# A change to a kernel

A Trainium2 kernel in raw Bass. Each change is traced through the code before it is run; then its result is given, and at the end why.

## The kernel

This version passes the check below. Parts that the changes do not touch are left out, as marked.

~~~python
from contextlib import ExitStack, contextmanager
import concourse.bass as bass
from concourse import mybir
F32 = mybir.dt.float32
F16 = mybir.dt.float16
BF16 = mybir.dt.bfloat16
I32 = mybir.dt.int32
ALU = mybir.AluOpType
ACT = mybir.ActivationFunctionType
AX = mybir.AxisListType
RMAX = bass.bass_isa.ReduceOp.max
P = 128
# ... lines 13 to 18 stand in the diff
CG = P // W
ROWS = CG * W
GB = ROWS // CG
BATCH = 7
# ... lines 23 to 25 left out
LEAK = 0.2
FAR = 1.0e6
def graph_layers(nc, x, src, dst, edge_type, W_msg, b_msg, edge_embed, W_ih, W_hh, b_ih, b_hh,
                 fc_weight, attn, eps, out):
    N, D = x.shape
# ... lines 31 to 33 left out
    NG = -(-E // (P * GROUP))
    TILES = NG * GROUP
    QN = QUAD * NODES
    NQ = -(-N // QN)
    NTL = NQ * QUAD
    SPANS = -(-N // P)
    NPAD = NTL * NODES
    MAXB = NG * SPANS
    KW = -(-(MAXB + 1) // P)
    GC = NG - 1
    CT = GC * GROUP
    CGN = CT // CG
    NBK = -(-CT // ROWS)
    CTX = NBK * P
    LO = P - NT
    HI = -(-N // LO)
    HW = HI * W
    PW = 3 * D + NT
    XROW = PW + 1
    WIDE = max(NPAD, NTL * D, HI * ROWS, 4 * CTX)
    assert CT == CGN * CG and CGN % 2 == 0 and (2 * CG) % RING == 0 and (2 * CG) % CB == 0
    assert N + P <= NPAD + 1 and HW <= 512 and PW <= 512 and NBK <= 16 and 3 * CTX <= NTL * D
    assert N * 2203 < 2 ** 24 and all(n * 2203 >> 18 == n // LO for n in range(N))
    rows = nc.dram_tensor("rows", [NPAD, 2 * D], F32).ap()
    parts = nc.dram_tensor("parts", [NPAD, 3 * D], BF16).ap()
    first_of = nc.dram_tensor("first_of", [1, P * KW], I32).ap()
# ... lines 60 to 65 stand in the diff
            return ctx.enter_context(nc.sbuf_tensor(name, shape, dt))
        def psum(name, shape, dt, ctx):
            return ctx.enter_context(nc.psum_tensor(name, shape, dt))
        def sem(name):
            return whole.enter_context(nc.semaphore(name))
        nodes = sb("nodes", [NODES, NTL, D], F32)
        work = sb("work", [P, WIDE], F32)
        sums = sb("sums", [P, max(NPAD, 4 * CTX)], F32)
        small_rows = sb("small_rows", [P, max(NPAD, HI * D)], F32)
        counts = small_rows[0:NT, :]
        src_tab = sb("src_tab", [P, TILES], I32)
        bodies_i = sb("bodies_i", [P, 1], I32)
        trips_i = sb("trips_i", [P, 1], I32)
        skip_i = sb("skip_i", [P, 1], I32)
        iota_f = sb("iota_f", [P, P], F32)
        ident = sb("ident", [P, P], F32)
        ident_b = sb("ident_b", [P, P], BF16)
# ... lines 83 to 94 left out
        dl = sb("dl", [P, GROUP], F32)
        idx = sb("idx", [P, NC, CHUNK], I32)
        chunk_begun = sem("chunk_begun")
        @contextmanager
        def every_body(eng):
            bodies = eng.value_load(bodies_i[0:1, 0:1], min_val=1, max_val=MAXB)
            with eng.Fori(0, bodies) as k:
                yield k
        def node_of(eng, k):
            return eng.value_load(first_of[:, bass.ds(k, 1)], min_val=0, max_val=N - 1)
        def column(eng, k):
            return eng.value_load(column_of[:, bass.ds(k, 1)], min_val=0, max_val=TILES - GROUP)
# ... lines 107 to 114 left out
        with ExitStack() as ph:
# ... lines 116 to 187 left out
            turned = sem("turned0")
# ... lines 189 to 209 left out
            with nc.Block() as block:
                @block.sync
                def _(sp):
# ... lines 213 to 230 left out
                    for tab_i, edges in ((dst_i, dst), (src_tab, src), (type_i, edge_type)):
# ... lines 232 to 235 left out
                        at = full * P * GROUP
# ... lines 237 to 260 left out
                def _(pool):
# ... lines 262 to 287 left out
                def _(act):
# ... lines 289 to 330 left out
                def _(pe):
                    def turn(what):
                        for b in range(NBK):
                            t = pe.transpose(in_banks(b), what[:, b, :], ident[0:ROWS, 0:ROWS])
                        t.then_inc(turned, 1)
# ... lines 336 to 349 left out
                    for g in range(GB):
                        mm = pe.matmul(small_ps[0:ROWS, 256 + g * NBK:256 + (g + 1) * NBK],
# ... lines 352 to 361 left out
                def _(dve):
# ... lines 363 to 525 left out
        with layer0 as ph:
# ... lines 527 to 529 left out
            now = sb("now", [P, 2, 3, CG], F32, ph)
# ... lines 531 to 543 left out
            at_now = sb("at_now", [P, 1], I32, ph)
# ... lines 545 to 560 left out
            body_in = sem("body_in")
            body_begun = sem("body_begun")
# ... lines 563 to 578 left out
            with nc.Block() as block:
                @block.sync
                def _(sp):
# ... lines 582 to 587 left out
                    body, bodies, tmp = (sp.alloc_register(f"{name}_left") for name in ("body", "bodies", "tmp"))
                    sp.reg_mov(body, sp.value_load(skip_i[0:1, 0:1], min_val=1, max_val=MAXB))
                    sp.reg_mov(bodies, sp.value_load(bodies_i[0:1, 0:1], min_val=1, max_val=MAXB))
                    with every_left(sp) as k:
                        at_body = sp.snap(body, min_val=0, max_val=P * KW - 1)
                        col = column(sp, at_body)
# ... lines 594 to 611 left out
                def _(pool):
                    pool.memset(nodes[:, ft:NTL, :], 0.0).then_inc(nodes_set, 1)
                    pool.memset(sums[:, 0:NPAD], 0.0).then_inc(zeroed0, 1)
                    pool.memset(counts[:, 0:NPAD], 0.0).then_inc(zeroed0, 1)
                    with every_left(pool) as k:
                        for c in range(NC):
                            pool.wait_ge(idx_in[c], 16 * k + 16)
                            pool.sem_inc(chunk_begun, 1)
                            for i in range(CHUNK):
                                pool.indirect_dma_start(
                                    got[:, c, i, :], None, x,
                                    bass.IndirectOffsetOnAxis(ap=idx[:, c, i:i + 1], axis=0)
                                ).then_inc(gathered[c], 16)
                @block.vector
                def _(dve):
# ... lines 627 to 639 left out
                    def base_of(g):
                        return dve.value_load(base_i[:].rearrange("o b g -> o (b g)")[:, bass.ds(g, 1)],
                                              min_val=0, max_val=N - 1)
                    def make_pair(k, first):
                        for h in range(2):
# ... lines 645 to 648 left out
                            at = None if first else base_of(g - 2)
# ... lines 650 to 682 left out
                    with every_left(dve) as k:
# ... lines 684 to 687 left out
                        at = dve.value_load(at_now[0:1, 0:1], min_val=0, max_val=N - 1)
# ... lines 689 to 711 left out
                def _(act):
# ... lines 713 to 746 left out
                def _(pe):
                    def apply(g, h, b0, b1):
                        for b in range(b0, b1):
                            mm = pe.matmul(span_ps[0:ROWS, h, 0:PW], cols_sb[:, h, b, :], x_parts[:, b, 0:PW],
# ... lines 751 to 791 left out
                    with every_left(pe) as k:
                        for c in range(NC):
# ... lines 794 to 797 left out
                            for i in range(CHUNK):
# ... lines 799 to 801 left out
                                mm = pe.matmul(sum_ps[:, 0:P], got[:, c, i, :], hot[:, c % 2, i, :],
                                               start=(n == 0), stop=(n == GROUP - 1))
                            mm.then_inc(summed, 1)
        with ExitStack() as ph:
            msg = sb("msg", [P, QN], F32, ph)
            r_s = sb("r_s", [P, QN], F32, ph)
# ... lines 808 to 827 left out
            with nc.Block() as block:
                @block.tensor
                def _(pe):
# ... lines 831 to 854 left out
                def _(act):
# ... lines 856 to 861 left out
                    with act.Fori(0, NQ) as q:
# ... lines 863 to 866 left out
                        act.activation(r_s[:], r_ps[:, 0:QN], ACT.Sigmoid, bias=brz[:, 0:1]).then_inc(r_done, 1)
                        act.wait_ge(gates, 3 * q + 6)
                        act.wait_ge(y_done, 4 * q + 4)
                        act.activation(z_s[:], z_ps[:, 0:QN], ACT.Sigmoid, bias=brz[:, 1:2]).then_inc(z_done, 1)
                        act.wait_ge(pre_done, 2 * q + 4)
                        act.activation(n_s[:], t_s[:], ACT.Tanh, bias=bih[:, 2:3]).then_inc(n_done, 1)
                @block.vector
                def _(dve):
                    dve.sem_inc(pre_done, 2)
                    dve.sem_inc(y_done, 4)
                    with dve.Fori(0, NQ) as q:
# ... lines 878 to 880 left out
                        dve.scalar_tensor_tensor(out=t_s[:], in0=h_ps[:, 0:QN], scalar=bhh[:, 2:3], in1=r_s[:],
                                                 op0=ALU.add, op1=ALU.mult).then_inc(pre_done, 1)
                        dve.wait_ge(pre_done, 2 * q + 3)
                        dve.tensor_tensor(t_s[:], t_s[:], i_ps[:, 0:QN], ALU.add).then_inc(pre_done, 1)
                        dve.wait_ge(n_done, q + 1)
                        dve.wait_ge(z_done, q + 2)
                        dve.tensor_tensor(d_s[:], work[:, cols], n_s[:], ALU.subtract).then_inc(y_done, 1)
                        dve.wait_ge(y_done, 4 * q + 5)
                        dve.tensor_tensor(d_s[:], d_s[:], z_s[:], ALU.mult).then_inc(y_done, 1)
                        dve.wait_ge(y_done, 4 * q + 6)
                        dve.tensor_tensor(d_s[:], d_s[:], n_s[:], ALU.add).then_inc(y_done, 1)
                        dve.wait_ge(y_done, 4 * q + 7)
                        dve.tensor_tensor(work[:, cols], work[:, cols], d_s[:], ALU.add).then_inc(y_done, 1)
        with ExitStack() as ph:
# ... lines 895 to 901 left out
            with nc.Block() as block:
                @block.tensor
                def _(pe):
                    for q in range(NQ):
                        pe.wait_ge(y_copied, q + 1)
                        for i in range(QUAD):
                            tile = q * QUAD + i
                            pe.matmul(deg_ps[:, tile:tile + 1], counts[:, tile * NODES:(tile + 1) * NODES],
                                      ones[0:NT, :], start=True, stop=True)
                            t = pe.transpose(y_ps[:, q % 2, i, :], work[:, tile * NODES:(tile + 1) * NODES], ident[:])
                        t.then_inc(y_turned, 1)
                @block.scalar
                def _(act):
                    act.sem_inc(y_copied, 2)
                    for q in range(NQ):
                        act.wait_ge(y_turned, q + 1)
                        act.copy(nodes[:, q * QUAD:(q + 1) * QUAD, :], y_ps[:, q % 2, :, :]).then_inc(y_copied, 1)
                    act.wait_ge(spread, 1)
                    act.activation(rstd[:], rstd[:], ACT.Sqrt).then_inc(spread, 1)
                @block.vector
                def _(dve):
                    for q in range(NQ):
                        dve.wait_ge(y_copied, q + 3)
                        if q:
                            dve.wait_ge(aggr_done, QUAD * q)
                        for i in range(QUAD):
                            dve.bn_stats(stats[:, i, :], nodes[:, q * QUAD + i, :]).then_inc(stats_done, 1)
                        for i in range(QUAD):
                            dve.wait_ge(stats_done, QUAD * q + i + 1)
                            dve.bn_aggr(moments[:, q * QUAD + i, :], stats[:, i, :]).then_inc(aggr_done, 1)
                    dve.wait_ge(aggr_done, NTL)
                    dve.tensor_scalar(rstd[:], moments[:, :, 1], LN_EPS, None, ALU.add).then_inc(spread, 1)
                    dve.tensor_scalar(rdeg[:], deg_ps[:, 0:NTL], 1.0, None, ALU.max).then_inc(stats_done, 1)
                    dve.wait_ge(stats_done, NTL + 1)
# ... lines 936 to 943 stand in the diff
                    for b in range(2):
                        quad(h, b)
            if NQ % 2:
                quad(NQ // 2, 0)
        proj = work[0:NODES, 0:NTL * D].rearrange("p (t f) -> p t f", f=D)
        with ExitStack() as ph:
# ... lines 950 to 955 stand in the diff
            f_turned = sem("f_turned")
            f_copied = sem("f_copied")
            p_done = sem("p_done")
            p_copied = sem("p_copied")
# ... lines 960 to 966 stand in the diff
            with nc.Block() as block:
# ... lines 968 to 973 stand in the diff
                                                  rstd[:, t:t + 1], ALU.subtract, ALU.mult).then_inc(normed, 1)
                        if q >= 2:
                            n = q - 2
                            b, pr = n % 2, proj[:, n * QUAD:(n + 1) * QUAD, :]
                            dve.wait_ge(p_copied, n + 3)
                            dve.tensor_tensor(rest[:, b, :, :], pr, split[:, b, :, 0, :], ALU.subtract
                                              ).then_inc(cut, 1)
                            dve.wait_ge(cut, 3 * n + 1)
                            dve.tensor_copy(split[:, b, :, 1, :], rest[:, b, :, :]).then_inc(cut, 1)
                            dve.wait_ge(cut, 3 * n + 2)
                            dve.tensor_tensor(split[:, b, :, 2, :], rest[:, b, :, :], split[:, b, :, 1, :],
                                              ALU.subtract).then_inc(cut, 1)
                @block.tensor
                def _(pe):
# ... lines 988 to 993 stand in the diff
                            t = pe.transpose(f_ps[:, b, i * NODES:(i + 1) * NODES],
                                             nodes[:, q * QUAD + i, :],
                                             ident[0:NODES, 0:NODES])
# ... lines 997 to 999 left out
                        for i in range(QUAD):
                            mm = pe.matmul(p_ps[:, b, i, :], f_s[:, b, i * NODES:(i + 1) * NODES], wT[:, 1, :],
                                           start=True, stop=True)
                        mm.then_inc(p_done, 1)
                @block.scalar
                def _(act):
                    act.sem_inc(f_copied, 2)
                    act.sem_inc(p_copied, 2)
                    def copy_quad(h, b):
                        q = h * 2 + b
                        act.wait_ge(f_turned, q + 1)
                        act.wait_ge(p_done, q + 1)
                        act.copy(f_s[:, b, :], f_ps[:, b, 0:QN]).then_inc(f_copied, 1)
                        act.wait_ge(p_done, q + 3)
                        act.copy(proj[:, bass.ds(q * QUAD, QUAD), :], p_ps[:, b, :, :])
# ... lines 1015 to 1024 stand in the diff
                        q = h * 2 + b
                        t = bass.ds(q * QUAD, QUAD)
                        sp.wait_ge(normed, QUAD * q + QUAD)
                        sp.dma_start(rows_q[:, t, D:2 * D], nodes[:, t, :]).then_inc(feat_out, 16)
                        sp.wait_ge(p_copied, q + 3)
                        sp.dma_start(rows_q[:, t, 0:D], proj[:, t, :]).then_inc(proj_out, 16)
# ... lines 1031 to 1252 stand in the diff
            m_turned = sem("m_turned")
            steps = sem("steps")
            spread = sem("spread1")
            finished = sem("finished")
# ... lines 1257 to 1259 left out
            HERE = NTL * 3 // 4 // QUAD * QUAD + QUAD if NQ > 4 else NTL
            def normalise(eng, tiles, done):
                for t in tiles:
                    eng.tensor_scalar(nodes[:, t, :], nodes[:, t, :], moments[:, t, 0:1], rstd[:, t:t + 1],
                                      ALU.subtract, ALU.mult).then_inc(done, 1)
            with nc.Block() as block:
                @block.tensor
                def _(pe):
                    for q in range(NQ):
                        if q >= 2:
                            pe.wait_ge(steps, S * (q - 2) + 2)
                        for i in range(QUAD):
                            tile = q * QUAD + i
                            t = pe.transpose(m_ps[:, q % 2, i, :], sums[:, tile * NODES:(tile + 1) * NODES], ident[:])
                        t.then_inc(m_turned, 1)
                @block.scalar
                def _(act):
                    act.wait_ge(spread, 1)
                    act.activation(rstd[:], rstd[:], ACT.Sqrt).then_inc(spread, 1)
                @block.vector
                def _(dve):
                    dve.sem_inc(steps, 1)
                    for q in range(NQ):
# ... lines 1283 to 1285 left out
                        dve.tensor_tensor(mean_s[:], m_ps[:, q % 2, :, :],
                                          rdeg[:, t].unsqueeze(2).to_broadcast([NODES, QUAD, D]), ALU.mult
                                          ).then_inc(steps, 1)
                        dve.wait_ge(steps, S * q + 2)
                        dve.scalar_tensor_tensor(out=nodes[:, t, :], in0=nodes[:, t, :], scalar=c_x[:],
                                                 in1=mean_s[:], op0=ALU.mult, op1=ALU.add).then_inc(steps, 1)
# ... lines 1292 to 1297 left out
                    dve.wait_ge(steps, S * NQ + 1)
                    dve.tensor_scalar(rstd[:], moments[:, :, 1], LN_EPS, None, ALU.add).then_inc(spread, 1)
# ... lines 1300 to 1302 left out
                    dve.sem_inc(spread, 1)
                    normalise(dve, range(0, HERE), finished)
                @block.gpsimd
                def _(pool):
                    pool.wait_ge(spread, 4)
                    normalise(pool, range(HERE, NTL), finished_pool)
                @block.sync
                def _(sp):
                    n = 0
                    starts = sorted(range(0, ft, 4), key=lambda t: t - (HERE if t >= HERE else 0))
                    for at in starts:
                        m = min(4, ft - at)
                        if at >= HERE:
                            sp.wait_ge(finished_pool, at - HERE + m)
                        else:
                            sp.wait_ge(finished, at + m)
                        sp.dma_start(out[at * NODES:(at + m) * NODES, :].rearrange("(t p) f -> p t f", p=NODES),
                                     nodes[:, at:at + m, :]).then_inc(stored, 16)
# ... lines 1321 to 1346 left out
~~~

## The check

Each version is built for the chip and then run in the instruction-level simulator with its race detector on. The run must end, and the outputs must be finite and agree with the reference within bounds. A version can fail by a data race, a semaphore race, a deadlock, NaN or inf, wrong values, a read of memory that it has not written, or a refusal by the build. The simulator fills memory that was never written with NaN and refuses most reads of bytes that still belong to an earlier tile.

## Change 1, to the kernel above

~~~diff
--- before.py
+++ after.py
@@ -13,6 +13,11 @@
 CHUNK = 7
 NC = 4
 GROUP = CHUNK * NC
+STEP = 4
+NS = GROUP // STEP
+EXPAND = 5
+TURN = 6
+HALF = 3
 NODES = P
 QUAD = 4
 W = 6
@@ -60,6 +65,8 @@
     column_of = nc.dram_tensor("column_of", [1, P * KW], I32).ap()
     first_row = nc.dram_tensor("first_row", [1, P * KW], F32).ap()
     dst_rows = nc.dram_tensor("dst_rows", [P, TILES], F32).ap()
+    NBT = -(-TILES // P)
+    dst_row = nc.dram_tensor("dst_row", [1, NBT * P * P], F32).ap()
     dst_left = nc.dram_tensor("dst_left", [TILES, P], F32).ap()
     with ExitStack() as whole:
         def sb(name, shape, dt, ctx=whole):
@@ -936,8 +943,6 @@
                     dve.reciprocal(rdeg[:], rdeg[:])
                     dve.wait_ge(spread, 2)
                     dve.reciprocal(rstd[:], rstd[:])
-        first_f = sb("first_f", [P, P * KW], F32)
-        dst_f = sb("dst_f", [P, TILES], F32)
         def each_quad(eng, quad):
             if NQ > 1:
                 with eng.Fori(0, NQ // 2) as h:
@@ -950,6 +955,14 @@
             f_s = sb("f_s", [P, 2, QN], F32, ph)
             rest = sb("rest", [NODES, 2, QUAD, D], F32, ph)
             split = sb("split", [NODES, 2, QUAD, 3, D], BF16, ph)
+            dst_f = sb("dst_f", [P, TILES], F32, ph)
+            d_row = sums[:, 0:NBT * P].rearrange("p (b e) -> p b e", e=P)
+            d_ps = psum("d_ps", [P, NBT, P], F32, ph)
+            d_in = sem("d_in")
+            d_turned = sem("d_turned")
+            d_copied = sem("d_copied")
+            d_out = sem("d_out")
+            full_b, last_m = TILES // P, TILES % P
             f_ps = psum("f_ps", [P, 2, 512], F32, ph)
             p_ps = psum("p_ps", [NODES, 2, QUAD, D], F32, ph)
             normed = sem("normed")
@@ -960,7 +973,6 @@
             cut = sem("cut")
             feat_out = sem("feat_out")
             proj_out = sem("proj_out")
-            first_in = sem("first_in")
             parts_out = [sem(f"parts_out{b}") for b in range(2)]
             rows_q = rows[0:NTL * NODES, :].rearrange("(t p) f -> p t f", p=NODES)
             parts_q = parts[0:NTL * NODES, :].rearrange("(t p) (s f) -> p t s f", p=NODES, s=3)
@@ -968,6 +980,12 @@
                 @block.vector
                 def _(dve):
                     for q in range(NQ + 2):
+                        if q == min(4, NQ):
+                            dve.wait_ge(d_turned, 1)
+                            if last_m:
+                                dve.tensor_copy(d_row[0:last_m, full_b, :], d_ps[0:last_m, full_b, :]
+                                                ).then_inc(d_copied, 1)
+                            dve.tensor_copy(d_row[:, 0:full_b, :], d_ps[:, 0:full_b, :]).then_inc(d_copied, 1)
                         if q < NQ:
                             for t in range(q * QUAD, (q + 1) * QUAD):
                                 dve.tensor_scalar(nodes[:, t, :], nodes[:, t, :], moments[:, t, 0:1],
@@ -988,6 +1006,12 @@
                     pe.sem_inc(p_done, 2)
                     for q in range(NQ):
                         b = q % 2
+                        if q == min(2, NQ - 1):
+                            pe.wait_ge(d_in, 16)
+                            for j in range(NBT):
+                                m = min(P, TILES - j * P)
+                                t = pe.transpose(d_ps[0:m, j, :], dst_f[:, j * P:j * P + m], ident[:])
+                            t.then_inc(d_turned, 1)
                         pe.wait_ge(normed, QUAD * q + QUAD)
                         pe.wait_ge(f_copied, q + 1)
                         for i in range(QUAD):
@@ -1015,10 +1039,19 @@
                         act.wait_ge(parts_out[b], 16 * h + 16)
                         act.copy(split[:, b, :, 0, :], p_ps[:, b, :, :]).then_inc(p_copied, 1)
                     each_quad(act, copy_quad)
+                @block.gpsimd
+                def _(pool):
+                    pool.wait_ge(d_copied, 1 + (last_m > 0))
+                    pool.dma_start(dst_row[:, 0:full_b * P * P].rearrange("o (b p e) -> p (o b) e", p=P, e=P),
+                                   d_row[:, 0:full_b, :]).then_inc(d_out, 16)
+                    if last_m:
+                        pool.dma_start(dst_row[:, full_b * P * P:full_b * P * P + last_m * P]
+                                       .rearrange("o (p e) -> (o p) e", e=P), d_row[0:last_m, full_b, :]
+                                       ).then_inc(d_out, 16)
+                    pool.wait_ge(d_out, 16 * (1 + (last_m > 0)))
                 @block.sync
                 def _(sp):
-                    sp.dma_start(first_f[:], first_row.to_broadcast([P, P * KW])).then_inc(first_in, 16)
-                    sp.dma_start(dst_f[:], dst_rows).then_inc(first_in, 16)
+                    sp.dma_start(dst_f[:], dst_rows).then_inc(d_in, 16)
                     for b in range(2):
                         sp.sem_inc(parts_out[b], 16)
                     def store_quad(h, b):
@@ -1031,222 +1064,276 @@
                         sp.wait_ge(cut, 3 * q + 3)
                         sp.dma_start(parts_q[:, t, :, :], split[:, b, :, :, :]).then_inc(parts_out[b], 16)
                     each_quad(sp, store_quad)
-                    sp.wait_ge(first_in, 32)
                     sp.wait_ge(feat_out, 16 * NQ)
                     sp.wait_ge(proj_out, 16 * NQ)
                     for b in range(2):
                         sp.wait_ge(parts_out[b], 16 * ((NQ + 1 - b) // 2) + 16)
         with ExitStack() as ph:
-            got = sb("got1", [P, NC, CHUNK, 2 * D], F32, ph)
-            hot = sb("hot1", [P, NC, CHUNK, P], BF16, ph)
-            hot_t = sb("hot_t", [P, 2, CHUNK, P], BF16, ph)
-            whot = sb("whot", [P, 2, CHUNK, P], F32, ph)
-            win_in = sb("win_in", [P, 3, D], BF16, ph)
-            win = sb("win", [P, 3, D], BF16, ph)
-            s_s = sb("s_s", [P, CHUNK, D], F32, ph)
-            l_s = sb("l_s", [P, CHUNK, D], F32, ph)
-            pr_s = sb("pr_s", [P, CHUNK, D], F32, ph)
-            q_s = sb("q_s", [P, NC, CHUNK], F32, ph)
-            e_s = sb("e_s", [P, NC, CHUNK], F32, ph)
-            gate_s = sb("gate_s", [P, NC, CHUNK], F32, ph)
-            eg_s = sb("eg_s", [P, NC, CHUNK], F32, ph)
-            w_s = sb("w_s", [P, NC, CHUNK], F32, ph)
-            hot_ps = psum("hot_ps", [P, 2, 1024], BF16, ph)
-            er_ps = psum("er_ps", [P, 2, 1024], F32, ph)
+            got = sb("got1", [P, NS, STEP, 2 * D], F32, ph)
+            whot = sb("whot", [P, NS, STEP, P], F32, ph)
+            hot_t = sb("hot_t", [P, NS, STEP * P], BF16, ph)
+            dst_b = work[:, 0:NS * STEP * P].rearrange("p (c e) -> p c e", c=NS)
+            apart1 = sb("apart1", [P, STEP * P], BF16, ph)
+            idx1 = sb("idx1", [P, NS, STEP], I32, ph)
+            win = sb("win", [P, 2, 3, D], BF16, ph)
+            dl_in = sb("dl_in", [P, GROUP], F32, ph)
+            first_dl = sb("first_dl", [P, 1], F32, ph)
+            first_t = sb("first_t", [P, 1], F32, ph)
+            at_now = sb("at_now1", [P, 1], I32, ph)
+            less = sb("less", [P, 1], F32, ph)
+            pos = sb("pos", [P, 1], F32, ph)
+            one1 = sb("one1", [P, 1], F32, ph)
+            l_s = sb("l_s", [P, STEP, D], F32, ph)
+            r_s = sb("r_s1", [P, STEP, D], F32, ph)
+            pr_s = sb("pr_s", [P, STEP, D], F32, ph)
+            q_s = sb("q_s", [P, NS, STEP], F32, ph)
+            e_s = sb("e_s", [P, NS, STEP], F32, ph)
+            gate_s = sb("gate_s", [P, NS, STEP], F32, ph)
+            eg_s = sb("eg_s", [P, NS, STEP], F32, ph)
+            w_s = sb("w_s", [P, NS, STEP], F32, ph)
+            er_ps = psum("er_ps", [P, NS, STEP * D], F32, ph)
             sum_ps = psum("sum_ps1", [P, 512], F32, ph)
-            idx_in = [sem(f"idx_in1_{c}") for c in range(NC)]
-            gathered = [sem(f"gathered1_{c}") for c in range(NC)]
-            win_loaded = sem("win_loaded")
-            win_copied = sem("win_copied")
-            dl_done = sem("dl_done1")
+            idx_in = [sem(f"idx_in1_{c}") for c in range(NS)]
+            gathered = [sem(f"gathered1_{c}") for c in range(NS)]
+            dst_in = [sem(f"dst_in1_{c}") for c in range(NS)]
+            first_in = sem("first_in")
+            body_in = sem("body_in1")
+            win_in = [sem(f"win_in{h}") for h in range(2)]
+            less_done = sem("less_done")
+            apart_done = sem("apart_done1")
             hot_done = sem("hot_done1")
-            turned = sem("turned")
-            hot_copied = sem("hot_copied")
             er_done = sem("er_done")
+            q_done = sem("q_done")
+            gate_done = sem("gate_done")
             s_done = sem("s_done")
-            q_done = sem("q_done")
+            leaked = sem("leaked")
             l_done = sem("l_done")
             e_done = sem("e_done")
-            gate_done = sem("gate_done")
             eg_done = sem("eg_done")
             w_done = sem("w_done")
+            dl_done = sem("dl_done1")
             whot_done = sem("whot_done")
             summed = sem("summed1")
             zeros_set = sem("zeros_set")
             added = sem("added1")
+            body_begun = sem("body_begun1")
+            LATE = 2
             with nc.Block() as block:
                 @block.sync
                 def _(sp):
-                    sp.dma_start(win_in[:].rearrange("p s f -> p (s f)"), parts[bass.ds(node_of(sp, 0), P), :]
-                                 ).then_inc(win_loaded, 16)
-                    first_col = column(sp, 0)
-                    for c in range(NC):
-                        sp.dma_start(idx[:, c, :], src_tab[:, bass.ds(first_col + c * CHUNK, CHUNK)]
-                                     ).then_inc(idx_in[c], 16)
+                    def load_first(k):
+                        sp.dma_start(first_t[:], first_row[:, bass.ds(k, 1)].to_broadcast([P, 1])).then_inc(first_in, 16)
+                    def load_dst(c, col):
+                        sp.dma_start(dst_b[:, c, :],
+                                     dst_row[:, bass.ds(col * P + c * STEP * P, STEP * P)].to_broadcast([P, STEP * P])
+                                     ).then_inc(dst_in[c], 16)
+                    def load_idx(c, col):
+                        sp.dma_start(idx1[:, c, :], src_tab[:, bass.ds(col + c * STEP, STEP)]).then_inc(idx_in[c], 16)
+                    def load_window(h, at):
+                        sp.dma_start(win[:, h, :, :].rearrange("p s f -> p (s f)"), parts[bass.ds(at, P), :]
+                                     ).then_inc(win_in[h], 16)
+                    col = column(sp, 0)
+                    load_first(0)
+                    for c in range(NS):
+                        load_idx(c, col)
+                        load_dst(c, col)
+                    at_first = node_of(sp, 0)
+                    for h in range(2):
+                        load_window(h, at_first)
                     with every_body(sp) as k:
-                        at = node_of(sp, k + 1)
-                        col = column(sp, k + 1)
-                        sp.wait_ge(win_copied, k + 1)
-                        sp.dma_start(win_in[:].rearrange("p s f -> p (s f)"), parts[bass.ds(at, P), :]
-                                     ).then_inc(win_loaded, 16)
-                        for c in range(NC):
-                            sp.wait_ge(gathered[c], 16 * CHUNK * k + 16 * CHUNK)
-                            sp.dma_start(idx[:, c, :], src_tab[:, bass.ds(col + c * CHUNK, CHUNK)]
-                                         ).then_inc(idx_in[c], 16)
+                        sp.wait_ge(less_done, k + 1)
+                        sp.sem_inc(body_begun, 1)
+                        load_first(k + 1)
+                        col = column(sp, k)
+                        sp.wait_ge(dl_done, k + 1)
+                        sp.sem_inc(body_begun, 1)
+                        sp.dma_start(dl_in[:], dst_rows[:, bass.ds(col, GROUP)]).then_inc(body_in, 16)
+                        sp.dma_start(first_dl[:], first_row[:, bass.ds(k, 1)].to_broadcast([P, 1])).then_inc(body_in, 16)
+                        sp.dma_start(at_now[0:1, 0:1], first_of[:, bass.ds(k, 1)]).then_inc(body_in, 16)
+                        col_next = column(sp, k + 1)
+                        at_next = node_of(sp, k + 1)
+                        for c in range(NS):
+                            if c in (0, HALF + 1):
+                                sp.wait_ge(er_done, NS * k + (HALF if c == 0 else NS) + 1)
+                                sp.sem_inc(body_begun, 1)
+                                load_window(c > 0, at_next)
+                            sp.wait_ge(apart_done, NS * k + c + 1)
+                            sp.sem_inc(body_begun, 1)
+                            load_dst(c, col_next)
+                            sp.wait_ge(gathered[c], 16 * STEP * k + 16 * STEP)
+                            sp.sem_inc(body_begun, 1)
+                            load_idx(c, col_next)
+                        sp.sem_inc(body_begun, 1)
+                    bodies = sp.value_load(bodies_i[0:1, 0:1], min_val=1, max_val=MAXB)
+                    sp.wait_ge(first_in, bodies * 16 + 16)
+                    for h in range(2):
+                        sp.wait_ge(win_in[h], bodies * 16 + 16)
+                    for c in range(NS):
+                        sp.wait_ge(dst_in[c], bodies * 16 + 16)
+                        sp.wait_ge(idx_in[c], bodies * 16 + 16)
+                    sp.sem_inc(body_begun, 1)
                 @block.gpsimd
                 def _(pool):
                     with every_body(pool) as k:
-                        for c in range(NC):
+                        for c in range(NS):
                             pool.wait_ge(idx_in[c], 16 * k + 16)
                             pool.sem_inc(chunk_begun, 1)
-                            pool.wait_ge(summed, NC * k + c + 1)
+                            pool.wait_ge(summed, NS * k + c + 1)
                             pool.sem_inc(chunk_begun, 1)
-                            for i in range(CHUNK):
+                            for i in range(STEP):
                                 pool.indirect_dma_start(
                                     got[:, c, i, :], None, rows,
-                                    bass.IndirectOffsetOnAxis(ap=idx[:, c, i:i + 1], axis=0)
+                                    bass.IndirectOffsetOnAxis(ap=idx1[:, c, i:i + 1], axis=0)
                                 ).then_inc(gathered[c], 16)
+                            if c in (HALF - 1, NS - 2):
+                                pool.wait_ge(gathered[c], 16 * STEP * k + 16 * STEP)
+                                pool.sem_inc(chunk_begun, 1)
                 @block.vector
                 def _(dve):
-                    def relative(k, col):
-                        dve.tensor_scalar(dl[:], dst_f[:, bass.ds(col, GROUP)],
-                                          first_f[:, bass.ds(k, 1)], None, ALU.subtract).then_inc(dl_done, 1)
-                    def one_hot(c, k):
-                        dve.wait_ge(whot_done, NC * k + c + 1)
-                        dve.tensor_tensor(
-                            hot[:, c, :, :],
-                            iota_f[:].unsqueeze(1).to_broadcast([P, CHUNK, P]),
-                            dl[:, c * CHUNK:(c + 1) * CHUNK].unsqueeze(2).to_broadcast([P, CHUNK, P]),
-                            ALU.is_equal).then_inc(hot_done, 1)
+                    def weigh(c, n):
+                        dve.wait_ge(w_done, n + 2)
+                        dve.wait_ge(summed, n + 1)
+                        for i in range(STEP):
+                            at = c * STEP + i
+                            m = dve.tensor_scalar(whot[:, c, i, :], iota_f[:], dl[:, at:at + 1], w_s[:, c, i:i + 1],
+                                                  ALU.is_equal, ALU.mult)
+                        m.then_inc(whot_done, 1)
                     def add_body(at, k):
-                        dve.wait_ge(summed, NC * k + NC)
+                        dve.wait_ge(summed, NS * k + NS)
                         dve.tensor_tensor(sums[:, bass.ds(at, P)], sums[:, bass.ds(at, P)],
                                           sum_ps[:, 0:P], ALU.add).then_inc(added, 1)
-                    dve.memset(got[:, NC - 1, :, D:2 * D], 0.0).then_inc(zeros_set, 1)
-                    dve.memset(whot[:, 1, :, :], 0.0).then_inc(zeros_set, 1)
+                    dve.memset(got[:, NS - LATE:NS, :, D:2 * D], 0.0).then_inc(zeros_set, 1)
+                    dve.memset(whot[:, NS - LATE:NS, :, :], 0.0).then_inc(zeros_set, 1)
                     dve.memset(sums[:, 0:NPAD], 0.0).then_inc(zeros_set, 1)
-                    relative(0, column(dve, 0))
+                    dve.memset(w_s[:, NS - 1, :], 0.0).then_inc(zeros_set, 1)
+                    dve.memset(one1[:], 1.0).then_inc(zeros_set, 1)
+                    dve.tensor_tensor_reduce(pr_s[:, 0, :], ident[:], iota_f[:], -1.0, 0.0,
+                                             ALU.mult, ALU.add, pos[:]).then_inc(zeros_set, 1)
+                    dve.memset(dl[:], -1.0).then_inc(dl_done, 1)
+                    dve.wait_ge(zeros_set, 6)
                     dve.wait_ge(dl_done, 1)
-                    one_hot(0, 0)
-                    one_hot(1, 0)
-                    one_hot(2, 0)
-                    dve.wait_ge(zeros_set, 3)
-                    dve.sem_inc(q_done, 2)
-                    before = dve.alloc_register("before")
+                    dve.sem_inc(w_done, 1)
+                    dve.sem_inc(whot_done, 1)
+                    dve.sem_inc(l_done, LATE)
+                    before, now = dve.alloc_register("before"), dve.alloc_register("now")
                     dve.reg_mov(before, 0)
+                    dve.reg_mov(now, 0)
                     with every_body(dve) as k:
-                        for c in range(NC):
-                            n = NC * k + c
+                        for c in range(NS):
+                            n = NS * k + c
                             el = got[:, c, :, 0:D]
-                            er = er_ps[:, c % 2, 0:CHUNK * D].rearrange("p (i f) -> p i f", f=D)
-                            dve.wait_ge(gathered[c], 16 * CHUNK * k + 16 * CHUNK)
-                            dve.wait_ge(er_done, n + NC + 1)
-                            dve.tensor_tensor(s_s[:], el, er, ALU.add).then_inc(s_done, 1)
-                            for i in range(CHUNK):
+                            er = er_ps[:, c, :].rearrange("p (i f) -> p i f", f=D)
+                            dve.wait_ge(gathered[c], 16 * STEP * k + 16 * STEP)
+                            dve.wait_ge(er_done, n + 2)
+                            for i in range(STEP):
                                 mm = dve.tensor_tensor_reduce(pr_s[:, i, :], el[:, i, :], er[:, i, :], 1.0, 0.0,
                                                               ALU.mult, ALU.add, q_s[:, c, i:i + 1])
                             mm.then_inc(q_done, 1)
-                            dve.wait_ge(s_done, n + 1)
-                            dve.scalar_tensor_tensor(out=l_s[:], in0=s_s[:], scalar=LEAK, in1=s_s[:],
-                                                     op0=ALU.mult, op1=ALU.max).then_inc(l_done, 1)
+                            dve.wait_ge(q_done, n + 1)
+                            dve.tensor_tensor(er, el, er, ALU.add).then_inc(s_done, 1)
                             if c == 1:
-                                col = column(dve, k + 1)
-                                dve.wait_ge(hot_done, NC * k + NC)
-                                relative(k + 1, col)
+                                dve.wait_ge(body_in, 48 * k + 48)
+                                dve.wait_ge(whot_done, n + 1)
+                                dve.sem_inc(body_begun, 1)
+                                dve.reg_mov(now, dve.value_load(at_now[0:1, 0:1], min_val=0, max_val=N - 1))
+                                dve.tensor_scalar(dl[:], dl_in[:], first_dl[:], None, ALU.subtract
+                                                  ).then_inc(dl_done, 1)
                                 dve.wait_ge(dl_done, k + 2)
-                            one_hot((c + 3) % NC, k + (c + 3) // NC)
-                            dve.wait_ge(l_done, n + 1)
-                            for i in range(CHUNK):
+                            weigh((c - 1) % NS, n - 1)
+                            dve.wait_ge(leaked, n + 1)
+                            dve.tensor_tensor(l_s[:], r_s[:], er, ALU.max).then_inc(l_done, 1)
+                            dve.wait_ge(l_done, n + 1 + LATE)
+                            for i in range(STEP):
                                 mm = dve.tensor_tensor_reduce(l_s[:, i, :], l_s[:, i, :], a_all[:], 1.0, 0.0,
                                                               ALU.mult, ALU.add, e_s[:, c, i:i + 1])
                             mm.then_inc(e_done, 1)
-                            if c == 0:
+                            if c == LATE:
                                 add_body(dve.snap(before, min_val=0, max_val=N - 1), k)
-                                dve.reg_mov(before, node_of(dve, k))
+                                dve.reg_mov(before, now)
                             dve.wait_ge(gate_done, n + 1)
                             dve.wait_ge(e_done, n + 1)
                             dve.tensor_tensor(eg_s[:, c, :], e_s[:, c, :], gate_s[:, c, :], ALU.mult
                                               ).then_inc(eg_done, 1)
-                    add_body(dve.snap(before, min_val=0, max_val=N - 1),
-                             dve.value_load(bodies_i[0:1, 0:1], min_val=1, max_val=MAXB))
+                    bodies = dve.value_load(bodies_i[0:1, 0:1], min_val=1, max_val=MAXB)
+                    weigh(NS - 1, bodies * NS - 1)
+                    add_body(dve.snap(before, min_val=0, max_val=N - 1), bodies)
                 @block.scalar
                 def _(act):
-                    def copy_hot(c, k):
-                        n = NC * k + c
-                        act.wait_ge(turned, n + 1)
-                        act.wait_ge(er_done, n + NC - 1)
-                        act.copy(hot_t[:, c % 2, :, :],
-                                 hot_ps[:, c % 2, 0:CHUNK * P].rearrange("p (i e) -> p i e", e=P)
-                                 ).then_inc(hot_copied, 1)
-                    def copy_window(k):
-                        act.wait_ge(win_loaded, 16 * k + 16)
-                        act.wait_ge(er_done, NC * k + NC)
-                        act.copy(win[:], win_in[:]).then_inc(win_copied, 1)
-                    act.sem_inc(hot_copied, 2)
-                    act.sem_inc(whot_done, NC)
-                    copy_window(0)
-                    copy_hot(0, 0)
-                    copy_hot(1, 0)
+                    def match(c, k):
+                        m = NS * k + c
+                        act.wait_ge(dst_in[c], 16 * k + 16)
+                        act.wait_ge(less_done, k + 1)
+                        act.wait_ge(hot_done, m + 1)
+                        act.activation(apart1[:], dst_b[:, c, :], ACT.Abs, bias=less[:]).then_inc(apart_done, 1)
+                        act.wait_ge(apart_done, m + 1)
+                        act.wait_ge(er_done, m - TURN + 1)
+                        act.activation(hot_t[:, c, :], apart1[:], ACT.Relu, scale=-1.0, bias=one1[:]
+                                       ).then_inc(hot_done, 1)
+                    def offset(k):
+                        act.wait_ge(first_in, 16 * k + 16)
+                        act.wait_ge(apart_done, NS * k)
+                        act.activation(less[:], first_t[:], ACT.Identity, scale=-1.0, bias=pos[:]).then_inc(less_done, 1)
+                    act.sem_inc(hot_done, 1)
+                    act.wait_ge(zeros_set, 6)
+                    act.wait_ge(first_in, 16)
+                    act.activation(less[:], first_t[:], ACT.Identity, scale=-1.0, bias=pos[:]).then_inc(less_done, 1)
+                    for c in range(TURN):
+                        act.wait_ge(dst_in[c], 16)
+                        act.wait_ge(less_done, 1)
+                        act.wait_ge(hot_done, c + 1)
+                        act.activation(apart1[:], dst_b[:, c, :], ACT.Abs, bias=less[:]).then_inc(apart_done, 1)
+                        act.wait_ge(apart_done, c + 1)
+                        act.activation(hot_t[:, c, :], apart1[:], ACT.Relu, scale=-1.0, bias=one1[:]
+                                       ).then_inc(hot_done, 1)
                     with every_body(act) as k:
-                        for c in range(NC):
-                            n = NC * k + c
-                            act.wait_ge(q_done, n + 3)
+                        for c in range(NS):
+                            n = NS * k + c
+                            act.wait_ge(q_done, n + 1)
                             act.activation(gate_s[:, c, :], q_s[:, c, :], ACT.Sigmoid).then_inc(gate_done, 1)
-                            copy_hot((c + 2) % NC, k + (c + 2) // NC)
+                            act.wait_ge(s_done, n + 1)
+                            act.activation(r_s[:], er_ps[:, c, :].rearrange("p (i f) -> p i f", f=D), ACT.Copy,
+                                           scale=LEAK).then_inc(leaked, 1)
+                            if c == 1:
+                                offset(k + 1)
+                            match((c + TURN) % NS, k + (c + TURN) // NS)
                             act.wait_ge(eg_done, n + 1)
                             act.activation(w_s[:, c, :], eg_s[:, c, :], ACT.Sigmoid).then_inc(w_done, 1)
-                            act.wait_ge(w_done, n + 1)
-                            act.wait_ge(summed, n + NC - 1)
-                            for i in range(CHUNK):
-                                m = act.activation(whot[:, c % 2, i, :], hot[:, c, i, :], ACT.Copy,
-                                                   scale=w_s[:, c, i:i + 1])
-                            m.then_inc(whot_done, 1)
-                            if c == NC - 2:
-                                copy_window(k + 1)
                 @block.tensor
                 def _(pe):
-                    def turn(c, k):
-                        n = NC * k + c
-                        pe.wait_ge(hot_done, n + 1)
-                        pe.wait_ge(hot_copied, n + 1)
-                        for i in range(CHUNK):
-                            t = pe.transpose(hot_ps[:, c % 2, i * P:(i + 1) * P], hot[:, c, i, :], ident_b[:])
-                        t.then_inc(turned, 1)
-                    def sum_rows(c):
-                        for i in range(CHUNK):
-                            mm = pe.matmul(sum_ps[:, 0:P], got[:, c, i, D:2 * D], whot[:, c % 2, i, :],
-                                           start=(c == 0 and i == 0), stop=(c == NC - 1 and i == CHUNK - 1))
+                    def expand(c, k):
+                        m = NS * k + c
+                        if c in (0, HALF):
+                            pe.wait_ge(win_in[c > 0], 16 * k + 16)
+                        pe.wait_ge(hot_done, m + 2)
+                        for i in range(STEP):
+                            for part in range(3):
+                                mm = pe.matmul(er_ps[:, c, i * D:(i + 1) * D], hot_t[:, c, i * P:(i + 1) * P],
+                                               win[:, int(c >= HALF), part, :], start=(part == 0), stop=(part == 2))
+                        mm.then_inc(er_done, 1)
+                    def sum_rows(c, n):
+                        pe.wait_ge(whot_done, n + 3)
+                        for i in range(STEP):
+                            mm = pe.matmul(sum_ps[:, 0:P], got[:, c, i, D:2 * D], whot[:, c, i, :],
+                                           start=(c == 0 and i == 0), stop=(c == NS - 1 and i == STEP - 1))
                         mm.then_inc(summed, 1)
-                    pe.sem_inc(er_done, NC)
-                    pe.sem_inc(summed, NC - 1)
-                    def expand(c, k):
-                        n = NC * k + c
-                        if c == 0:
-                            pe.wait_ge(win_copied, k + 1)
-                        pe.wait_ge(hot_copied, n + 3)
-                        pe.wait_ge(q_done, n + 1)
-                        for i in range(CHUNK):
-                            for part in range(3):
-                                mm = pe.matmul(er_ps[:, c % 2, i * D:(i + 1) * D], hot_t[:, c % 2, i, :],
-                                               win[:, part, :], start=(part == 0), stop=(part == 2))
-                        mm.then_inc(er_done, 1)
-                    turn(0, 0)
-                    turn(1, 0)
-                    pe.wait_ge(zeros_set, 3)
-                    pe.matmul(sum_ps[:, 0:P], got[:, NC - 1, 0, D:2 * D], whot[:, 1, 0, :], start=True, stop=False)
-                    expand(0, 0)
+                    pe.sem_inc(er_done, 1)
+                    pe.sem_inc(summed, NS - LATE)
+                    for c in range(EXPAND):
+                        expand(c, 0)
+                    pe.wait_ge(zeros_set, 6)
+                    pe.matmul(sum_ps[:, 0:P], got[:, NS - LATE, 0, D:2 * D], whot[:, NS - LATE, 0, :],
+                              start=True, stop=False)
                     with every_body(pe) as k:
-                        for c in range(NC):
-                            n = NC * k + c
-                            expand((c + 1) % NC, k + (c + 1) // NC)
-                            turn((c + 2) % NC, k + (c + 2) // NC)
-                            if c == 1:
+                        for c in range(NS):
+                            n = NS * k + c
+                            if c == LATE:
                                 pe.wait_ge(added, k + 1)
-                            pe.wait_ge(whot_done, n + NC)
-                            sum_rows((c - 1) % NC)
+                            sum_rows((c - LATE) % NS, n - LATE)
+                            pe.wait_ge(l_done, n + 1)
+                            expand((c + EXPAND) % NS, k + (c + EXPAND) // NS)
                     bodies = pe.value_load(bodies_i[0:1, 0:1], min_val=1, max_val=MAXB)
-                    pe.wait_ge(whot_done, bodies * NC + NC)
-                    sum_rows(NC - 1)
+                    for c in range(NS - LATE, NS):
+                        sum_rows(c, bodies * NS - NS + c)
         with ExitStack() as ph:
             mean_s = sb("mean_s", [NODES, QUAD, D], F32, ph)
             m_ps = psum("m_ps", [NODES, 2, QUAD, D], F32, ph)
~~~

### Trace

1. Hunks, in order.
 - Constants: `STEP = 4`, `NS = 7`, `EXPAND = 5`, `TURN = 6`, `HALF = 3`.
 - New DRAM `dst_row [1, NBT*P*P]`. `first_f` and the persistent `dst_f` go.
 - Projection phase: `dst_f`, `d_row` (a view of `sums`), `d_ps`, semaphores `d_in`, `d_turned`, `d_copied`, `d_out`; two DVE copies, PE transposes and a pool block.
 - Edge phase rewritten: seven slots of four tiles, `dst_b` over `work`, two-half `win`, `er_ps` of seven slots, new semaphores, and all five engine bodies.

2. Layout of `dst_row`. `pe.transpose(d_ps[0:m, j, :], dst_f[:, j*P:j*P+m])` puts the edge e of tile j*128+p at `d_ps[p, j, e]`. The DRAM view `p (o b) e` has address b*16384 + p*128 + e, that is tile*128 + e. `load_dst` reads `col*P + c*512`, 512 long. With col at most TILES-28, its end is TILES*128, exactly what the two stores cover.

3. Order in that phase. At q = min(2, NQ-1) PE waits only on `d_in` and then goes on. DVE at q = 4 waits on `d_turned`; by then it has normalised quads 0..3 and finished cuts for quads 0 and 1, which PE served before its q = 2. No cycle. `d_copied` reaches 1 or 2, as pool awaits. Pool then awaits all of `d_out`, so `sums` may be zeroed and `dst_row` read in the next block. No printed line of the phase uses `sums` otherwise.

4. PSUM. `d_ps` takes NBT*512 bytes beside four banks. E is not printed, so NBT is unknown. If NBT is not a multiple of 4, would `f_ps` start inside the same bank? How `psum_tensor` places tensors is not shown, so this stays a small open risk. In the edge phase D = 128 (the transposes use `work` with P rows as D), so each `er_ps` slot is 4*128*4 = 2048 bytes, one bank; 7 + 1 for `sum_ps` = 8 banks, which the Trainium skill's PSUM page gives as the whole.

5. SBUF. `got1` remains 28672 bytes. `whot` grows to 14336, while `hot1` (7168) and three 3584-byte buffers go or shrink to 2048. Growth is small. `dst_b` needs 3584 columns of `work`; WIDE is at least NPAD, not printed as a number. `proj` in `work` was stored and `proj_out` awaited before.

6. Values. `pos` sums ident*iota*(-1), that is -p. `less` = -first - p. `apart1` = |dst - first - p|; in bf16 0 and 1 are exact and larger values never round below 1. `Relu(1 - apart)` is the one-hot with window row on partitions, correct as the stationary operand. `max(0.2*s, s)` is the leak; gate and weight formulas are kept. `whot` is `is_equal` then `mult`, with dl and w in the scalars.

7. ACT matches. `hot_done` starts at 1; match m waits m+1, so every earlier Relu is done before `apart1` is rewritten. `er_done` starts at 1; match m waits m-5, so expand m-7 has finished with that `hot_t` slot. At k=0, c=1: m = 7; `offset(1)` waits `apart_done` 7, and matches 0..6 are done. Then match 7 uses slot 0, body 1, `less_done` 2. Holds for each k.

8. PE expand. Iteration n expands n+5, waiting `hot_done` n+7, met by ACT's iteration n-1. `l_done` starts at 2; wait n+1 means the max of n-2 is complete, and slot (n+5)%7 = (n-2)%7. DVE's reduce, the in-place add and ACT's copy precede that max through `q_done`, `s_done` and `leaked`. DVE waits `er_done` n+2, so index n is expanded. Does in-place DVE data leak into the next accumulation? Each column block opens with `start=(part == 0)`, and blocks run one after another. The add has only one PSUM input, which the skill's PSUM page limits to one.

9. Windows. SP reloads half 0 at `er_done` 7k+4 (expands 0..2 done) and half 1 at 7k+8 (all seven). PE uses half 1 from c = 3. Expand 7k+6 comes at PE iteration 7k+1, well before expand(3, k+1) at c = 5 needs the reload. `load_window(c > 0, ...)` indexes with a bool, which is a Python int.

10. Sums. `summed` starts at 5; PE iteration n sums n-2, so index j completes at j+8. Gather n waits n+1, index n-7 done. Weigh j waits j+1, index j-7 done. Sum j waits `whot_done` j+3; weigh starts at -1 with initial 1, so weigh j gives j+3. First trips: j = -2 uses zero slot 5, j = -1 zero slot 6 with `w_s` zero and dl -1; gathers of slots 5 and 6 wait for those sums. Add at c = 2 waits 7k+7, reached after PE iteration 7k+1; PE then waits `added` k+1 before `start`.

11. dl and registers. At c = 1 DVE waits `body_in` 48k+48 and `whot_done` n+1 = weigh 7k-1 finished. It loads `now`, rewrites dl, and weighs index 7k. SP rewrites `dl_in` only at `dl_done` k+1, after the previous read. `before` takes `now` at c = 2, after adding the previous body.

12. Could SP starve ACT? `dst_in[c']` for match at n = 7k+c'+1 needs gathers through 7k+c'-1, older than n. `load_first(k+1)` needs SP out of body k-1, whose last wait is gather 7k-1. Each dependency points to an earlier iteration; no cycle.

13. Shared semaphores. `w_done` has one DVE increment, then ACT's, whose first follows `eg_done`, after DVE's wait for 1. `gathered[c]` cannot advance a body before SP's own wait passes, since `idx_in[c]` follows it. `body_begun` is never awaited. The three `body_in` DMAs are awaited as a full total.

14. Last trip, B bodies. Sums of 7B-2 and 7B-1 wait `whot_done` 7B+1 and 7B+2; DVE's tail weigh supplies the latter. `summed` ends at 5 + 7B + 2 = 7B+7, as the last add waits. SP awaits the surplus loads at 16B+16. The surplus body B reads table entries which the removed code also read at k+1; their writes are left out.

15. Weighing. No count fails. Open points are the unseen PSUM placement of `d_ps`, the width of `work`, and the semaphore total. The riskiest new access is the in-place add into `er_ps` with PE reusing the bank; `pe.wait_ge(l_done, n + 1)` closes it. The forecast is a pass.

Verdict before the run: it passes the check (chance of passing: 77 in 100).

### Result

The version passed the check. It also gave the right result on a Trainium2 chip.

## Why change 1 passed

A near version failed with a data race:

~~~text
PsumBankConflict: PSUM bank conflict (core 0): DVE READ(sum_ps1) and the earlier PE WRITE(sum_ps1) both use PSUM bank 7, partitions 0-31, and nothing orders them: the earlier instruction is PE instruction #6498 and engine DVE is only synchronized with PE instructions through #6442.
Prior Instruction I-4327 :  PE Matmult out=[dt.float32@sum_ps1_set+128:[[512, 128], [1, 128]]] in=[dt.float32@whot_set+3456:[[3584, 128], [1, 128]], dt.float32@got1_set+7040:[[7168, 128], [1, 128]]] start_tensor_calc=False stop_tensor_calc=True tile_size=(128, 128) tile_position=(0, 0)  update:S[summed1]++1
[cut]
~~~

From that version to this one (the hunks that bear on the fault; one other is left out):

~~~diff
--- before.py
+++ after.py
@@ -1199,9 +1199,8 @@
                                                   ALU.is_equal, ALU.mult)
                         m.then_inc(whot_done, 1)
-                    def add_half(h, at, k):
-                        dve.wait_ge(summed, NS * k + (NS if h else HALF))
-                        dve.wait_ge(added[1 - h], k + h)
+                    def add_body(at, k):
+                        dve.wait_ge(summed, NS * k + NS)
                         dve.tensor_tensor(sums[:, bass.ds(at, P)], sums[:, bass.ds(at, P)],
-                                          sum_ps[:, h * P:h * P + P], ALU.add).then_inc(added[h], 1)
+                                          sum_ps[:, 0:P], ALU.add).then_inc(added, 1)
                     dve.memset(got[:, NS - LATE:NS, :, D:2 * D], 0.0).then_inc(zeros_set, 1)
                     dve.memset(whot[:, NS - LATE:NS, :, :], 0.0).then_inc(zeros_set, 1)
@@ -1242,9 +1241,4 @@
                                 dve.wait_ge(dl_done, k + 2)
                             weigh((c - 1) % NS, n - 1)
-                            if c == 1:
-                                add_half(0, dve.snap(before, min_val=0, max_val=N - 1), k)
-                            if c == HALF + 1:
-                                add_half(1, dve.snap(before, min_val=0, max_val=N - 1), k)
-                                dve.reg_mov(before, now)
                             dve.wait_ge(leaked, n + 1)
                             dve.tensor_tensor(l_s[:], r_s[:], er, ALU.max).then_inc(l_done, 1)
@@ -1254,4 +1248,7 @@
                                                               ALU.mult, ALU.add, e_s[:, c, i:i + 1])
                             mm.then_inc(e_done, 1)
+                            if c == LATE:
+                                add_body(dve.snap(before, min_val=0, max_val=N - 1), k)
+                                dve.reg_mov(before, now)
                             dve.wait_ge(gate_done, n + 1)
                             dve.wait_ge(e_done, n + 1)
@@ -1260,6 +1257,5 @@
                     bodies = dve.value_load(bodies_i[0:1, 0:1], min_val=1, max_val=MAXB)
                     weigh(NS - 1, bodies * NS - 1)
-                    for h in range(2):
-                        add_half(h, dve.snap(before, min_val=0, max_val=N - 1), bodies)
+                    add_body(dve.snap(before, min_val=0, max_val=N - 1), bodies)
                 @block.scalar
                 def _(act):
@@ -1318,22 +1314,19 @@
                         pe.wait_ge(whot_done, n + 3)
                         for i in range(STEP):
-                            h = int(c >= HALF)
-                            mm = pe.matmul(sum_ps[:, h * P:h * P + P], got[:, c, i, D:2 * D], whot[:, c, i, :],
-                                           start=(c in (0, HALF) and i == 0),
-                                           stop=(c in (HALF - 1, NS - 1) and i == STEP - 1))
+                            mm = pe.matmul(sum_ps[:, 0:P], got[:, c, i, D:2 * D], whot[:, c, i, :],
+                                           start=(c == 0 and i == 0), stop=(c == NS - 1 and i == STEP - 1))
                         mm.then_inc(summed, 1)
                     pe.sem_inc(er_done, 1)
                     pe.sem_inc(summed, NS - LATE)
-                    pe.wait_ge(zeros_set, 6)
-                    for h in range(2):
-                        pe.matmul(sum_ps[:, h * P:h * P + P], got[:, NS - LATE, 0, D:2 * D],
-                                  whot[:, NS - LATE, 0, :], start=True, stop=(h == 0))
                     for c in range(EXPAND):
                         expand(c, 0)
+                    pe.wait_ge(zeros_set, 6)
+                    pe.matmul(sum_ps[:, 0:P], got[:, NS - LATE, 0, D:2 * D], whot[:, NS - LATE, 0, :],
+                              start=True, stop=False)
                     with every_body(pe) as k:
                         for c in range(NS):
                             n = NS * k + c
-                            if c in (LATE, LATE + HALF):
-                                pe.wait_ge(added[c > LATE], k + 1)
+                            if c == LATE:
+                                pe.wait_ge(added, k + 1)
                             sum_rows((c - LATE) % NS, n - LATE)
                             pe.wait_ge(l_done, n + 1)
~~~

The easiest place to break is `sum_ps`, which PE accumulates into and DVE reads. The Trainium skill's PSUM page decides it: two engines on one bank and quadrant collide even at disjoint columns, so order must hold per bank.

The near version kept two halves of one bank, `h * P:h * P + P`, and let DVE read half 0 at `NS * k + HALF`. `summed` starts at 5 and index j brings it to j+8, so 7k+3 covers only index 7k-5, while PE still adds 7k-4 to 7k-1 into half 1. The message fits: I-4327 writes `sum_ps1_set+128`, and `whot_set+3456` = 6·512+384 is slot 6, tile 3, with stop set. The DVE read is likely `add_half(0, ...)`, since half 1's wait, 7k+7, covers slot 6.

Now one group fills columns 0:P. `dve.wait_ge(summed, NS * k + NS)` waits for index 7k-1, the body's last matmul. `pe.wait_ge(added, k + 1)` holds index 7k, the next write, until DVE has read. That pair also orders successive updates of overlapping `sums` windows: `summed` 7k+7 lies behind PE's wait for `added` k, so dropping `added[1 - h]` is safe.

The trace in hindsight. The forecast was right. Step 10 decided it: 7k+7 is index 7k-1, and PE waits `added` k+1 before `start`. It stops at counts and never says the whole bank must stay quiet, nor does it close the read-after-write on `sums`; the waits close both. Step 15 puts the main risk in `er_ps`, while the near run broke at `sum_ps`.

Step 12 is false in "Each dependency points to an earlier iteration": at n = 7k+2, `pe.wait_ge(added, k + 1)` needs DVE's add of the same n. That add needs nothing from PE later than `summed` 7k+7, from PE iteration 7k+1, so there is still no cycle.

Steps 4, 5 and 14 left open PSUM placement, the width of `work` and the surplus table entries; the pass settles these for the tested shapes.

To carry over. When an accumulator is split or merged inside one PSUM bank, check that the reader's wait covers every matmul still writing that bank, not just the columns read, and that the next write waits for the reader.
